# A change to a kernel

A Trainium2 kernel in raw Bass. Each change is traced through the code before it is run; then its result is given, and at the end why.

## The inputs

From the reference program:

~~~python
kernel_name = 'mk_recurrent_d2_jaxref_r8_9a9610'
~~~

The reference program's inputs, by name, type and shape:

~~~text
L0_attn_x: float32 [8, 512, 128]
L0_attn_W_dq: float32 [64, 128]
L0_attn_W_uq: float32 [128, 64]
L0_attn_W_dkv: float32 [64, 128]
L0_attn_W_uk: float32 [128, 64]
L0_attn_W_uv: float32 [128, 64]
L0_attn_W_o: float32 [128, 128]
L0_ffn_w1: float32 [8, 128, 64]
L0_ffn_b1: float32 [8, 64]
L0_ffn_w2: float32 [8, 64, 128]
L0_ffn_b2: float32 [8, 128]
L0_ffn_centroids: float32 [8, 128]
L0_ffn_w_route: float32 [8, 128]
L1_attn_Wk: float32 [64, 128]
L1_attn_bk: float32 [64]
L1_attn_Wv: float32 [128, 128]
L1_attn_bv: float32 [128]
L1_attn_Wq: float32 [64, 128]
L1_attn_bq: float32 [64]
L1_attn_gamma: float32 [128]
L1_attn_beta: float32 [128]
L1_ffn_weight: float32 [128, 128]
~~~

## The kernel

This version passes the check below. Parts that the changes do not touch are left out, as marked.

~~~python
from contextlib import ExitStack
import concourse.bass as bass
from concourse import mybir
ALU = mybir.AluOpType
ACT = mybir.ActivationFunctionType
F32 = mybir.dt.float32
BF16 = mybir.dt.bfloat16
AX_X = mybir.AxisListType.X
P = 128
HEADS, HD = 16, 8
EXPERTS, HID = 8, 64
DS = 64
VK = 128 + DS
LR = 0.01
LN_EPS = 1e-5
NORM_EPS = 1e-12
# ... lines 17 to 25 stand in the diff
UNITS = 10
ONES = 1 + 0x3F80 / 2 ** 23
LEVELS = 7
SQ = 32
# ... lines 30 to 32 left out
A_LOGIT, A_GT, A_M0, A_H, A_V = 3, 4, 5, 9, 13
# ... lines 34 to 44 left out
    return 17 + 3 * (c - 1)
def c0_u(c):
    return 15 if c == 0 else 18 + 3 * (c - 1)
def c0_s(c):
# ... lines 49 to 59 stand in the diff
}
LAST_PLAN = {
    (0, 0): ["last:zero_state", "c_y2"], (0, 1): ["c_r3"], (0, 2): ["gb0", "ln2_stats", "c_u3"], (0, 3): ["c_y3"], (0, 4): ["gb1"],
    (0, 5): ["ln2_norm", "c_out"], (0, 6): ["pv0", "gb2"], (0, 8): ["gb3"], (0, 9): ["pv1", "c_xn2t", "ln3_stats"],
# ... lines 64 to 70 left out
    (5, 5): ["c_u1", "last:c_ffn"], (5, 6): ["c_y1", "last:lev_a1"], (5, 7): ["c_r2", "last:lev_d1"], (5, 8): ["c_u2", "last:lev_a2"],
    (5, 9): ["prev:c_y2", "last:lev_d2"], (6, 0): ["prev:c_r3", "last:lev_a3"], (6, 1): ["prev:c_u3", "last:lev_d3", "last:lev_a4"],
    (6, 2): ["prev:c_y3", "last:lev_d4"], (6, 3): ["prev:c_out", "last:lev_a5"], (6, 4): ["last:lev_d5"], (6, 5): ["last:lev_a6"],
    (6, 6): ["last:lev_d6"], (6, 7): ["last:c_u0"], (6, 8): ["last:c_y0"], (6, 9): ["last:c_r1"], (7, 0): ["last:c_u1", "last:c_y1"],
# ... lines 75 to 82 stand in the diff
class SecondLayer:
    TILES3, TILES2 = 10, 5
    def __init__(self, tiles3, tiles2, vk, squares, small, banks):
        (self.xn2, self.hn, self.kq, up, self.invT, squares4, blocks,
# ... lines 87 to 97 left out
class Seq:
    def __init__(self, c):
        self.c, self.parity = c, c % 2
    def count(self, per, k):
        return self.c * per + k
# ... lines 103 to 108 stand in the diff
        return n - 3
    return n
def after(eng, sem, value):
    if value > 0:
        eng.wait_ge(sem, value)
def two_layers(nc, x_in, W_dq, W_uq, W_dkv, W_uk, W_uv, W_o, w1_in, b1_in, w2_in, b2_in, cent_in, route_in,
               Wk_in, bk_in, Wv_in, bv_in, Wq_in, bq_in, gamma_in, beta_in, sign_in, out):
    SEQS, TOK, D = x_in.shape
# ... lines 117 to 119 left out
    NC = EXPERTS * HID // P
    assert D == P and NT == 4 and SEQS == SEQUENCES and NC == 4
    with ExitStack() as ctx:
        def sb(name, shape, dt=F32):
            return ctx.enter_context(nc.sbuf_tensor(name, shape, dt))
# ... lines 125 to 128 left out
        ps_s = psum("ps_s", [P, 2, 512])
        ps_e = psum("ps_e", [P, 2, 512])
        ps_v = psum("ps_v", [P, 512])
        ps_a = psum("ps_a", [P, 512])
# ... lines 133 to 139 stand in the diff
        low_sq = sb("low_sq", [P, SQ])
        up_sq = sb("up_sq", [P, IN_SQUARE, SQ])
        strict = sb("strict", [P, P])
# ... lines 143 to 148 stand in the diff
        uqT = sb("uqT", [QL, P])
        oT = sb("oT", [P, P])
        wqeT = sb("wqeT", [P, P])
        keffT = sb("keffT", [KVL, P])
        veff = sb("veff", [KVL, P])
        w_q = sb("w_q", [P, P])
        w_k = sb("w_k", [P, P])
# ... lines 156 to 158 left out
        cent_ss = sb("cent_ss", [EXPERTS, 1])
        cent_sq = sb("cent_sq", [EXPERTS, P])
        cent_rn = sb("cent_rn", [EXPERTS, 2])
# ... lines 162 to 179 left out
        qst = [sb(f"qst{p}", [P, HEADS, TOK], BF16) for p in range(2)]
        kst = [sb(f"kst{p}", [P, HEADS, TOK], BF16) for p in range(2)]
# ... lines 182 to 190 left out
        rn = sb("rn", [P, NT])
        parts = [sb(n, [P, PARTS, TOK], BF16) for n in ("qparts", "kparts")]
# ... lines 193 to 225 left out
        small = [[None] + [sb(f"last_{n}{m}", [P, NT] + shape) for m in (1, 2)]
                 for n, shape in (("stats", [6]), ("mv", [2]), ("vare", []), ("rstd", []))]
        last = SecondLayer([t.rearrange("p a (x d) -> p (a x) d", d=P) for t in done[:SecondLayer.TILES3]],
                           [t.rearrange("p a c -> p (a c)") for t in done[SecondLayer.TILES3:SecondLayer.TILES3 + SecondLayer.TILES2]],
# ... lines 230 to 238 stand in the diff
        stats0 stats1 stats2 mv0 mv1 mv2 var0 var1 var2 rstd0 rstd1 rstd2 norm0 norm1 norm2
        ss_ready ssm_ready rn_ready hi_ready mid_ready parts_ready
        cos_ready top_ready keep_ready dlt_ready ex_ready gm_ready gsum_ready grec_ready gate_ready
        ghi_ready grest_ready gmid_ready gparts_ready gelu_ready tg_ready
        nm_ready mhi_ready mrest_ready mmid_ready mparts_ready
        rden_ready attg_ready x1_ready
        diag_ready dtmp_ready inv1_ready invt_ready pair_ready blocks_ready tf_ready syg_ready out_ready""".split()
        S = {n: sem(n) for n in names}
        second_names = """c0_filled c0_emptied c1_filled c1_emptied stats1 stats2 mv1 mv2 var1 var2 rstd1 rstd2 norm1 norm2
        diag_ready dtmp_ready inv1_ready invt_ready pair_ready blocks_ready tf_ready syg_ready out_ready stored""".split()
        body.S = S
        last.S = {n: sem("last_" + n) for n in second_names}
# ... lines 251 to 253 left out
        def half(t, lv, a):
            return t[:, :, :].rearrange("p i (n a w) -> p i n a w", a=2, w=1 << lv)[:, :, :, a, :]
        def half_bank(bank, lv, a):
            return bank[:, :].rearrange("p (i n a w) -> p i n a w", i=NT, a=2, w=1 << lv)[:, :, :, a, :]
        def bcast(ap, axis, n):
            ap = ap.unsqueeze(axis)
# ... lines 260 to 266 stand in the diff
                        if step < GROUPS:
                            unit(cur, nxt, step, u)
                        for name in plan.get((step, u), []):
                            of = second if name in PLAN_SECOND else nxt if name in PLAN_NEXT else \
                                cur if name in PLAN_CURRENT or name.startswith("last:") else \
                                older if name in PLAN_OLDER else prev
                            name = name.removeprefix("last:").removeprefix("prev:")
                            if of is not None and name in pieces:
                                if name in ("pv0", "pv1"):
                                    pieces[name](of, step)
                                elif name in ("pv2", "yt"):
                                    pieces[name](of, step - 1)
# ... lines 279 to 288 stand in the diff
                iteration(*(seqs[t - behind] if t >= behind else None for behind in range(5)))
            iteration(None, *seqs[:SEQS - 5:-1])
            iteration(None, None, *seqs[:SEQS - 4:-1], plan=LAST_PLAN)
        x_view = x_in.rearrange("b (i p) d -> b p i d", p=P)
# ... lines 293 to 309 left out
        def _(sp):
            sp.dma_start(xn[:, :, :], x_view[0]).then_inc(S["x_loaded"], 16)
            for dst, src in first_loads:
                sp.dma_start(dst, src).then_inc(S["first_loaded"], 16)
            for dst, src in loads:
                sp.dma_start(dst, src).then_inc(S["loaded"], 16)
# ... lines 316 to 321 stand in the diff
                after(sp, S["x1_ready"], b.count(1, 0))
                sp.dma_start(x_res[:, :, :], dram(x_view, b)).then_inc(S["res_loaded"], 16)
# ... lines 324 to 373 stand in the diff
            sp.wait_ge(last.S["stored"], 16)
        @block.gpsimd
        def _(pool):
            g = nc.gpsimd
            steps = [0]
            def chain(ins):
                steps[0] += 1
                ins.then_inc(S["mask_step"], 1)
                pool.wait_ge(S["mask_step"], steps[0])
            chain(g.memset(b2f[:, :], 0.0))
            chain(g.memset(vecs[:, :], 0.0))
            chain(g.memset(vkrow[:, :], 0.0))
            g.memset(halfpow[:, :], -0.5).then_inc(S["small_zeroed"], 1)
            chain(g.memset(ident[:, :], 0.0))
            chain(g.affine_select(out=ident[:, :], in_=ident[:, :], compare_op=ALU.not_equal, fill=1.0, base=0,
# ... lines 389 to 410 stand in the diff
            chain(g.memset(cand[:, :, :, :], -3e38))
# ... lines 412 to 417 stand in the diff
                    chain(g.memset(vaug[:, :, odd:HEADS:FILLS, FW * odd + HD:FW * odd + HD + 1], 1.0))
                chain(g.memset(pick[:, :, :], 0.0))
                for r in range(PARTS):
                    chain(g.affine_select(out=pick[:, :, :].rearrange("p c (a f) -> p c a f", a=2),
                                          in_=pick[:, :, :].rearrange("p c (a f) -> p c a f", a=2),
                                          compare_op=ALU.not_equal, fill=1.0, base=-EXPERTS * r,
                                          pattern=[[-2, NC], [-1, 2], [0, HID]], channel_multiplier=1))
                chain(g.memset(strict[:, :], 1.0))
                chain(g.affine_select(out=strict[:, :], in_=strict[:, :], compare_op=ALU.is_gt, fill=0.0, base=0,
                                      pattern=[[1, P]], channel_multiplier=-1))
# ... lines 428 to 431 left out
                chain(g.affine_select(out=low, in_=low, compare_op=ALU.is_equal, fill=0.0, base=-1,
                                      pattern=[[-2, P // 2]], channel_multiplier=1))
# ... lines 434 to 438 left out
                for lv in range(1, IN_SQUARE + 1):
# ... lines 440 to 443 left out
                    chain(g.affine_select(out=second, in_=second, compare_op=ALU.is_ge, fill=0.0, base=0,
                                          pattern=[[-2 * w, nb], [0, w]], channel_multiplier=1))
                    chain(g.affine_select(out=second, in_=second, compare_op=ALU.is_ge, fill=0.0, base=w - 1,
                                          pattern=[[2 * w, nb], [0, w]], channel_multiplier=-1))
# ... lines 448 to 452 left out
                pool.sem_inc(S["masks_ready"], 1)
            def ln_rstd(n, b):
                r, o = second_layer(b) if n else (body, b)
                pool.wait_ge(r.S[f"mv{n}"], o.count(NT, NT))
# ... lines 457 to 462 stand in the diff
                pool.wait_ge(S["mid_ready"], b.count(2, n + 1))
                g.tensor_tensor(parts[n][:, 2, :], rest[n], parts[n][:, 1, :], ALU.subtract).then_inc(S["parts_ready"], 1)
            def token_norms(b):
                pool.wait_ge(S["ss_ready"], b.count(NT, NT))
                g.tensor_scalar(ssm[:, :], ss[:, :], NORM_EPS * NORM_EPS, None, ALU.max).then_inc(S["ssm_ready"], 1)
                pool.wait_ge(S["ssm_ready"], b.count(1, 1))
                after(pool, S["cos_ready"], b.count(1, 0))
                g.tensor_tensor(rn[:, :], ssm[:, :], halfpow[:, :], ALU.pow).then_inc(S["rn_ready"], 1)
            def gates(b):
# ... lines 472 to 474 left out
                g.tensor_copy(rows(0), bcast(gate[:, :, :], 2, PARTS)).then_inc(S["ghi_ready"], 1)
                pool.wait_ge(S["ghi_ready"], b.count(1, 1))
                g.tensor_tensor(grest[:, :, :], gate[:, :, :], gparts[:, :, 0, 0:EXPERTS], ALU.subtract).then_inc(S["grest_ready"], 1)
                pool.wait_ge(S["grest_ready"], b.count(1, 1))
                g.tensor_copy(rows(1), bcast(grest[:, :, :], 2, PARTS)).then_inc(S["gmid_ready"], 1)
                pool.wait_ge(S["gmid_ready"], b.count(1, 1))
                g.tensor_tensor(rows(2), bcast(grest[:, :, :], 2, PARTS), rows(1), ALU.subtract).then_inc(S["gparts_ready"], 1)
            def m_parts(b, half):
                H = HALF_HEADS
                pool.wait_ge(S["nm_ready"], b.count(2, half + 1))
                if half or b.c > 0:
                    pool.wait_ge(S["a_filled"], b.count(A_FILLS, a_number(b, (A_M1 - A_FILLS, A_M0)[half]) + 1))
                g.tensor_copy(mparts[:, :, 0, 0:H], nm[:, :, :]).then_inc(S["mhi_ready"], 1)
                pool.wait_ge(S["mhi_ready"], b.count(2, half + 1))
                g.tensor_tensor(nmrest[:, :, :], nm[:, :, :], mparts[:, :, 0, 0:H], ALU.subtract).then_inc(S["mrest_ready"], 1)
                pool.wait_ge(S["mrest_ready"], b.count(2, half + 1))
                g.tensor_copy(mparts[:, :, 1, 0:H], nmrest[:, :, :]).then_inc(S["mmid_ready"], 1)
                pool.wait_ge(S["mmid_ready"], b.count(2, half + 1))
                g.tensor_tensor(mparts[:, :, 2, 0:H], nmrest[:, :, :], mparts[:, :, 1, 0:H], ALU.subtract).then_inc(S["mparts_ready"], 1)
            def x1_piece(b):
# ... lines 495 to 498 left out
                pool.wait_ge(S["res_loaded"], b.count(16, 16))
                after(pool, S["out_ready"], b.count(1, -1))
                g.tensor_tensor(x1[p][:, :, :], x_res[:, :, :], att[:, :, :], ALU.add).then_inc(S["x1_ready"], 1)
            def c_gram(b):
                r, o = second_layer(b)
                pool.wait_ge(r.S["diag_ready"], o.count(P // SQ, P // SQ))
                g.tensor_tensor(r.a_sq, r.diag, bcast(low_sq[:, :], 1, NT), ALU.mult).then_inc(r.S["dtmp_ready"], 1)
                pool.wait_ge(r.S["dtmp_ready"], o.count(1, 1))
                g.tensor_tensor(r.inv_sq, bcast(eye_sq[:, :], 1, NT), r.a_sq, ALU.subtract).then_inc(r.S["inv1_ready"], 1)
                g.tensor_tensor(r.pair_up[:, 0, :, :], r.diag, bcast(up_sq[:, 0, :], 1, NT), ALU.mult).then_inc(r.S["pair_ready"], 1)
# ... lines 509 to 511 left out
            def c_out(b):
# ... lines 513 to 517 left out
                after(pool, r.S["stored"], o.count(16, 0))
                g.tensor_tensor(r.out_sb[:, :, :], x1[b.parity][:, :, :], r.syg[:, :, :], ALU.add).then_inc(r.S["out_ready"], 1)
            def zero_state(b):
                pool.wait_ge(S["e_filled"], b.count(GROUPS * UNITS, 0))
# ... lines 522 to 531 stand in the diff
            pe.wait_ge(S["const_ready"], 1)
            pe.wait_ge(S["first_loaded"], FIRST_LOADED)
            done = [0]
            def prep(ins):
                done[0] += 1
                ins.then_inc(S["prep_pe"], 1)
            def ready(n):
                pe.wait_ge(S["prep_out"], n)
# ... lines 540 to 548 left out
            ready(7)
            prep(mm(ps_a[:, 0:P], nat["dkv"][:, :], keffT[:, :], start=True, stop=True))
            ready(8)
# ... lines 552 to 558 stand in the diff
                prep(tr(ps_s[:, 0, 0:P], nat["wv"][:, :], ident[:, :]))
                prep(tr(ps_s[:, 1, 0:P], nat["sg"][:, :], ident[:, :]))
                prep(mm(ps_e[:, 0, 0:VK], ones_row[:, :], vkrow[:, :], start=True, stop=True))
                ready(17)
                prep(tr(ps_e[:, 1, 0:2 * EXPERTS], rw[:, :], ident[0:2 * EXPERTS, 0:2 * EXPERTS]))
# ... lines 564 to 570 stand in the diff
                r, o = second_layer(b)
                after(pe, r.S["c0_emptied"], o.count(C0_FILLS, n))
            def c1_fill(b, n):
                r, o = second_layer(b)
                after(pe, r.S["c1_emptied"], o.count(C1_FILLS, n))
            def tok(i):
                return slice(i * P, (i + 1) * P)
            def xnt(b):
# ... lines 579 to 583 left out
            def qk(b, n):
                a_fill(b, A_Q + n)
                mm(ps_a[:, :], (w_q, w_k)[n][:, :], xnT[b.parity][:, :], start=True, stop=True).then_inc(S["a_filled"], 1)
# ... lines 587 to 591 left out
            def logits(b):
# ... lines 593 to 596 left out
            def gt(b):
# ... lines 598 to 607 left out
            def gb(b, c):
                a_fill(b, A_GB + c)
                mm(ps_a[:, :], pick[:, c, :], gT[:, :], start=True, stop=True).then_inc(S["a_filled"], 1)
            def out_piece(b):
                a_fill(b, A_OUT)
                pe.wait_ge(S["b2_ready"], PARTS)
                for i in range(NT):
                    for c in range(NC):
                        mm(ps_a[:, tok(i)], hid[:, c, tok(i)], w2s[:, c, :], start=(i == 0 and c == 0), stop=False,
                           skip_group_check=True)
                    last = mm(ps_a[:, tok(i)], gT[:, tok(i)], b2s[:, :], start=False, stop=True, skip_group_check=True)
                last.then_inc(S["a_filled"], 1)
            def m_rows(b, half):
                a_fill(b, (A_M0, A_M1)[half])
                pe.wait_ge(S["mparts_ready"], b.count(2, half + 1))
# ... lines 623 to 626 left out
            def unit(cur, nxt, grp, u):
# ... lines 628 to 631 left out
            def e_unit(b, grp, u):
                q, k = qst[b.parity], kst[b.parity]
                bank = u % 2
                after(pe, S["e_emptied"], b.count(GROUPS * UNITS, UNITS * grp + u - 1))
                if grp % 2 == 0 and u == 0:
                    pe.wait_ge(S["mrow_loaded"], b.count(32, 8 * grp + 16))
# ... lines 638 to 641 left out
                else:
                    step = 384 if u < 8 else 256
                    diag = ps_e[:, bank, :].rearrange("p (a c) -> p a c", c=P)[:, 0:step // P + 1:step // P, :]
# ... lines 645 to 651 stand in the diff
                q, k = qst[b.parity], kst[b.parity]
# ... lines 653 to 670 stand in the diff
                    after(pe, S["v_emptied"], b.count(2 * FILLS, 2 * (grp // FILLS)))
                    if grp == 0:
                        pe.wait_ge(S["v_ready"], b.count(1, 1))
                        pe.wait_ge(S["a_emptied"], b.count(A_FILLS, a_number(b, A_V) + 1))
                pe.wait_ge(S["e_emptied"], b.count(GROUPS * UNITS, UNITS * grp + (4, 8, 10)[piece]))
# ... lines 676 to 682 left out
            def yt(b, grp):
                if grp % FILLS < FILLS - 1:
                    return
                pe.wait_ge(S["v_emptied"], b.count(2 * FILLS, 2 * (grp // FILLS) + 1))
# ... lines 687 to 703 left out
            def c_kt(b):
# ... lines 705 to 707 left out
                mm(r.ps_c0[:, :], wkT[:, :], r.hT[:, :], start=True, stop=True).then_inc(r.S["c0_filled"], 1)
            def c_qt(b):
                r, o = second_layer(b)
                c1_fill(b, C1_QT)
                mm(r.ps_c1[:, :], wqT[:, :], r.hT[:, :], start=True, stop=True).then_inc(r.S["c1_filled"], 1)
# ... lines 713 to 740 left out
            def lev_a(b, lv):
# ... lines 742 to 751 left out
                else:
                    pe.wait_ge(r.S["blocks_ready"], blocks_moved(b))
                    for i in range(NT):
                        last = mm(r.ps_c0[H:P, H * i:H * i + H], r.gram[0:H, i, H:P], r.inv_lo[0:H, i, :], start=True, stop=True,
                                  skip_group_check=True)
# ... lines 757 to 760 left out
            def lev_d(b, lv):
# ... lines 762 to 774 left out
                else:
                    for i in range(NT):
                        last = mm(r.ps_c1[0:H, H * i:H * i + H], r.a_hi[H:P, i, :], r.invT[H:P, i, H:P], start=True, stop=True,
                                  skip_group_check=True)
# ... lines 779 to 785 left out
            def c_r(b, c):
                r, o = second_layer(b)
                c0_fill(b, c0_r(c))
                mm(r.ps_c0[:, 0:P], r.kT[:, tok(c)], r.state[:, :], start=True, stop=True).then_inc(r.S["c0_filled"], 1)
# ... lines 790 to 797 left out
            def c_y(b, c):
# ... lines 799 to 807 left out
                else:
                    mm(r.ps_c0[:, 0:P], r.vk[:, c, VK - P:VK], r.u_sb[:, :], start=True, stop=True).then_inc(r.S["c0_filled"], 1)
            pieces = {"xnt": xnt, "q": lambda b: qk(b, 0), "k": lambda b: qk(b, 1), "v": v, "logits": logits, "gt": gt,
# ... lines 811 to 824 left out
        def _(act):
            af = nc.scalar.activation
            copy = nc.scalar.copy
            sqrt_hd = float(HD) ** 0.5
            act.wait_ge(S["first_loaded"], FIRST_LOADED)
            af(cent_sq[:, :], nat["cent"][:, :], ACT.Square, accum_out=cent_ss[:, :]).then_inc(S["cent_ss_ready"], 1)
# ... lines 831 to 850 stand in the diff
                prep(9, wvk[:, P:P + DS], ps_c0[:, 0:DS])
                prep(10, wqT[:, DS:P], ps_c1[:, 0:DS])
                prep(11, vecT[:, :], ps_v[:, 0:NC + 4])
                act.wait_ge(S["prep_out"], 12)
                nc.scalar.mul(bq_lr[:, :], vecT[:, NC + 3:NC + 4], LR).then_inc(S["prep_out"], 1)
                prep(12, wvk[:, 0:P], ps_s[:, 0, 0:P])
                act.wait_ge(S["prep_pe"], 13)
                af(sgT[:, :], ps_s[:, 1, 0:P], ACT.Sign).then_inc(S["prep_sign"], 1)
                act.wait_ge(S["prep_sign"], 1)
                nc.scalar.mul(sgT[:, :], sgT[:, :], 0.5).then_inc(S["prep_out"], 1)
                prep(14, vkbias[:, :], ps_e[:, 0, 0:VK])
                act.wait_ge(S["cent_rn_ready"], 1)
                nc.scalar.mul(rw[0:EXPERTS, :], nat["cent"][:, :], cent_rn[:, 1:2]).then_inc(S["prep_out"], 1)
# ... lines 864 to 872 left out
            def xnt(b):
                a_full(b, A_XNT)
                copy(xnT[b.parity][:, :], ps_a[:, :]).then_inc(S["a_emptied"], 1)
                after(act, S["rn_ready"], b.count(1, 0))
                for i in range(NT):
# ... lines 878 to 884 stand in the diff
                after(act, S["pv_used"], b.count(3 * GROUPS, 0))
                by_turn = ps_a[:, :].rearrange("p (i h t d) -> p i h t d", i=NT, t=FILLS, d=HD)
                copy(vaug[:, :, 0:HEADS:FILLS, 0:HD], by_turn[:, :, :, 0, :]).then_inc(S["v_ready"], 1)
                copy(vaug[:, :, 1:HEADS:FILLS, FW:FW + HD], by_turn[:, :, :, 1, :]).then_inc(S["a_emptied"], 1)
            def gates(b):
                act.wait_ge(S["dlt_ready"], b.count(1, 1))
                af(ex[:, :, :], dlt[:, :, :], ACT.Exp).then_inc(S["ex_ready"], 1)
            def gt(b):
                a_full(b, A_GT)
                copy(gT[:, :], ps_a[:, :].bitcast(BF16)[0:MAXROW, 0:TOK]).then_inc(S["a_emptied"], 1)
            def h(b, c):
                a_full(b, A_H + c)
                after(act, S["gelu_ready"], b.count(1, 0))
                af(hid[:, c, :], ps_a[:, :], ACT.Identity, bias=vecT[:, c:c + 1]).then_inc(S["a_emptied"], 1)
            def gelu(b):
                act.wait_ge(S["a_emptied"], b.count(A_FILLS, a_number(b, A_H + NC)))
                af(hid[:, :, :], hid[:, :, :], ACT.Gelu).then_inc(S["gelu_ready"], 1)
            def out_piece(b):
                a_full(b, A_OUT)
                af(tG[:, :], ps_a[:, :], ACT.Tanh).then_inc(S["tg_ready"], 1)
            def m_rows(b, half):
                a_full(b, (A_M0, A_M1)[half])
                after(act, S["mscratch_written"], b.count(32, 16 * half))
                copy(mrow[:, :], ps_a[:, :].bitcast(BF16)[0:PARTS * 32, 0:TOK]).then_inc(S["a_emptied"], 1)
            def unit(cur, nxt, grp, u):
                if cur is None:
                    return
                act.wait_ge(S["e_filled"], cur.count(GROUPS * UNITS, UNITS * grp + u + 1))
                if u in (0, 4, 8):
                    after(act, S["pv_used"], cur.count(3 * GROUPS, 3 * (grp - 1) + u // 4 + 1))
                af(prob[:, u, :], ps_e[:, u % 2, :], ACT.Exp).then_inc(S["e_emptied"], 1)
            def pv(b, grp):
                if grp != FILLS - 1:
                    return
                act.wait_ge(S["pv_used"], b.count(3 * GROUPS, 3 * grp + 3))
# ... lines 920 to 924 left out
            def c_ht(b):
                r, o = second_layer(b)
                c1_full(b, C1_HT)
                af(r.hT[:, :], r.ps_c1[:, :], ACT.Identity, bias=vecT[:, NC + 1:NC + 2], scale=vecT[:, NC:NC + 1]).then_inc(r.S["c1_emptied"], 1)
# ... lines 929 to 932 left out
            def c_qt(b):
                r, o = second_layer(b)
                c1_full(b, C1_QT)
                af(r.qT[:, :], r.ps_c1[:, :], ACT.Identity, bias=bq_lr[:, :], scale=LR).then_inc(r.S["c1_emptied"], 1)
# ... lines 937 to 957 left out
            def c_ffn(b):
# ... lines 959 to 961 left out
                af(r.tF[:, :], r.ps_c1[:, :], ACT.Tanh).then_inc(r.S["tf_ready"], 1)
# ... lines 963 to 966 left out
            pieces = {"xnt": xnt, "q": lambda b: split_hi(b, 0), "k": lambda b: split_hi(b, 1), "v": v, "gates": gates, "gt": gt,
# ... lines 968 to 972 left out
            for lv in range(1, LEVELS):
                pieces[f"lev_a{lv}"] = lambda b, lv=lv: lev_a(b, lv)
            pieces[f"lev_d{IN_SQUARE}"] = lev_d
            run(act, pieces, unit, prepare)
# ... lines 977 to 994 stand in the diff
                dve.wait_ge(S["prep_out2"], 2)
                vec.tensor_copy(b2p[:, 0, :], b2r[:, 0, :]).then_inc(S["prep_out2"], 1)
                dve.wait_ge(S["prep_out2"], 3)
                vec.tensor_tensor(b2r[:, 1, :], b2r[:, 0, :], b2p[:, 0, :], ALU.subtract).then_inc(S["prep_out2"], 1)
                dve.wait_ge(S["prep_out2"], 4)
                vec.tensor_copy(b2p[:, 1, :], b2r[:, 1, :]).then_inc(S["prep_out2"], 1)
                dve.wait_ge(S["prep_out2"], 5)
                vec.tensor_tensor(b2p[:, 2, :], b2r[:, 1, :], b2p[:, 1, :], ALU.subtract).then_inc(S["prep_out2"], 1)
                dve.wait_ge(S["prep_out2"], 6)
                for r in range(PARTS):
                    vec.tensor_copy(b2s[QUAD * r:QUAD * (r + 1), :], b2p[QUAD * r:QUAD * (r + 1), r, :]).then_inc(S["b2_ready"], 1)
                dve.wait_ge(S["const_ready"], 4)
                dve.wait_ge(S["prep_out"], PREP_OUT)
            def settle():
                dve.wait_ge(S["masks_ready"], 1)
# ... lines 1010 to 1017 left out
            def ln_stats(n, b):
                r, o = second_layer(b) if n else (body, b)
                if n == 0:
                    dve.wait_ge(S["x_loaded"], o.count(16, 16))
# ... lines 1022 to 1044 left out
            def split_rest(b, n):
                dve.wait_ge(S["hi_ready"], b.count(2, n + 1))
                after(dve, S["parts_ready"], b.count(2, 0))
                vec.tensor_tensor(rest[n], ps_a[:, :], parts[n][:, 0, :], ALU.subtract).then_inc(S["a_emptied"], 1)
            def logits(b):
# ... lines 1050 to 1058 left out
            def gates(b):
# ... lines 1060 to 1082 left out
            def unit(cur, nxt, mgrp, u):
                if nxt is None:
                    return
                i, keys, hds = S_UNIT[u]
# ... lines 1087 to 1089 left out
                h0 = head_of(mgrp, hds[0])
# ... lines 1091 to 1102 left out
            def yt(b, grp):
                fill = grp // FILLS
# ... lines 1105 to 1135 left out
            def lev_d(b, lv):
                r, o = second_layer(b)
                H = P // 2
                def bank(t, rows, width):
                    return t[rows, 0:NT * width].rearrange("p (i c) -> p i c", c=width)
                if lv <= IN_SQUARE:
                    c0_full(b, c0_d(lv))
                    vec.tensor_tensor(r.inv_sq, r.inv_sq, bank(r.ps_c0, slice(0, P), SQ), ALU.subtract).then_inc(r.S["c0_emptied"], 1)
# ... lines 1144 to 1149 left out
                elif lv == IN_SQUARE + 1:
                    c0_full(b, c0_d(lv))
                    rows = slice(SQ, 2 * SQ)
                    vec.tensor_scalar(r.inv_lo[rows, :, 0:SQ], bank(r.ps_c0, rows, SQ), -1.0, None, ALU.mult).then_inc(r.S["c0_emptied"], 1)
                    c1_full(b, c1_dt(lv))
                    rows = slice(0, SQ)
                    vec.tensor_scalar(r.invT[rows, :, SQ:2 * SQ], bank(r.ps_c1, rows, SQ), -1.0, None, ALU.mult).then_inc(r.S["invt_ready"], 1)
                    rows = slice(H, H + SQ)
                    vec.tensor_scalar(r.invT[rows, :, H + SQ:P], bank(r.ps_c1, rows, SQ), -1.0, None, ALU.mult).then_inc(r.S["c1_emptied"], 1)
                else:
                    c1_full(b, c1_dt(lv))
                    vec.tensor_scalar(r.invT[0:H, :, H:P], bank(r.ps_c1, slice(0, H), H), -1.0, None, ALU.mult).then_inc(r.S["c1_emptied"], 1)
# ... lines 1162 to 1172 left out
            def c_y(b, c):
# ... lines 1174 to 1180 left out
                else:
                    c1_full(b, C1_Y)
                    after(dve, r.S["syg_ready"], o.count(1, 0))
                    vec.tensor_tensor(r.sy[:, :, :], r.ps_c1[:, :].rearrange("p (i d) -> p i d", i=NT), r.xn2[:, :, :], ALU.add)\
# ... lines 1185 to 1191 stand in the diff
                pieces[f"c_r{c}"] = lambda b, c=c: c_r(b, c)
                pieces[f"c_y{c}"] = lambda b, c=c: c_y(b, c)
            for lv in range(1, LEVELS):
                pieces[f"lev_d{lv}"] = lambda b, lv=lv: lev_d(b, lv)
# ... lines 1196 to 1198 left out
S_UNIT = [(i, (P * i, P * i + P), (0, 1, 2, 3)) for i in range(4)] + [
# ... lines 1200 to 1223 left out
~~~

## The check

Each version is built for the chip and then run in the instruction-level simulator with its race detector on. The run must end, and the outputs must be finite and agree with the reference within bounds. A version can fail by a data race, a semaphore race, a deadlock, NaN or inf, wrong values, a read of memory that it has not written, or a refusal by the build. The simulator fills memory that was never written with NaN and refuses most reads of bytes that still belong to an earlier tile.

## Change 1, to the kernel above

~~~diff
--- before.py
+++ after.py
@@ -17,9 +17,10 @@
 NEG = -1e30
 PARTS = 3
 QUAD = 32
+STACK_DMAS, WRITE_DMAS = 4, 6
 PAIRS = PARTS * PARTS * HD
-FINE = 32
 MAXROW = 96
+SROWS = PAIRS + PARTS
 HALF_HEADS = 8
 GROUPS, GH = 4, 4
 FILLS, FH, FW = 2, 8, 16
@@ -49,11 +50,12 @@
     return 16 if c == 0 else 19 + 3 * (c - 1)
 PLAN = {
     (0, 0): ["c_y2"], (0, 1): ["c_r3", "gb0"], (0, 2): ["ln2_stats", "c_u3"], (0, 3): ["c_y3"], (0, 4): ["gb1", "ln2_norm"],
+    (0, 5): ["rn"],
     (0, 6): ["pv0", "c_xn2t", "ln3_stats", "c_out", "gb2"], (0, 7): ["ln3_norm"], (0, 8): ["gb3"], (0, 9): ["pv1", "c_ht"],
     (1, 0): ["load_x", "c_kt", "c_qt", "m_rows1"], (1, 1): ["c_vk", "out"], (1, 2): ["c_gram", "pv2"], (1, 3): ["logits"],
     (1, 4): ["yt", "c_ffn", "gates"], (1, 5): ["lev_a1"], (1, 6): ["pv0"], (1, 7): ["lev_d1"], (1, 8): ["gt"],
-    (1, 9): ["pv1", "lev_a2"], (2, 0): ["ln1_stats", "lev_d2", "m_parts0"], (2, 2): ["ln1_norm", "lev_a3", "pv2"], (2, 3): ["lev_d3"],
-    (2, 4): ["yt", "m_rows0", "zero"], (2, 5): ["lev_a4", "xnt"], (2, 6): ["pv0", "q", "lev_d4"], (2, 8): ["lev_a5", "k"],
+    (1, 9): ["pv1", "lev_a2"], (2, 0): ["ln1_stats", "lev_d2", "m_parts0"], (2, 2): ["ln1_rstd", "ln1_norm", "lev_a3", "pv2"], (2, 3): ["lev_d3"],
+    (2, 4): ["yt", "m_rows0"], (2, 5): ["lev_a4", "xnt"], (2, 6): ["pv0", "q", "lev_d4"], (2, 8): ["lev_a5", "k"],
     (2, 9): ["pv1", "lev_d5"], (3, 0): ["stacks0", "h0"], (3, 1): ["lev_a6"], (3, 2): ["h1", "lev_d6", "pv2"], (3, 3): ["c_u0"],
     (3, 4): ["h2", "yt", "c_y0"], (3, 5): ["c_r1"], (3, 6): ["pv0", "c_u1"], (3, 7): ["c_y1", "h3"], (3, 8): ["c_r2"],
     (3, 9): ["pv1", "c_u2"], (4, 0): ["m_parts1", "gelu", "stacks1"], (4, 1): ["pv2"], (4, 2): ["v"], (4, 3): ["yt", "x1"],
@@ -75,8 +77,9 @@
     (7, 1): ["last:c_r2"], (7, 2): ["last:c_u2"], (7, 3): ["last:c_y2"], (7, 4): ["last:c_r3"], (7, 5): ["last:c_u3"],
     (7, 6): ["last:c_y3"], (7, 7): ["last:c_out"],
 }
-PLAN_SECOND = ("load_x", "ln1_stats", "ln1_norm", "xnt", "q", "k", "stacks0", "stacks1", "zero")
-PLAN_NEXT = ("logits", "gates", "gt", "h0", "h1", "h2", "h3", "gelu", "v", "m_parts0", "m_rows0", "m_parts1")
+HEAD = ("load_x", "ln1_stats", "ln1_rstd", "ln1_norm", "xnt", "q", "k")
+PLAN_SECOND = ("load_x", "ln1_stats", "ln1_rstd", "ln1_norm", "xnt", "q", "k", "stacks0", "stacks1")
+PLAN_NEXT = ("rn", "logits", "gates", "gt", "h0", "h1", "h2", "h3", "gelu", "v", "m_parts0", "m_rows0", "m_parts1")
 PLAN_OLDER = ("c_y2", "c_r3", "c_u3", "c_y3", "c_out")
 PLAN_CURRENT = ("gb0", "gb1", "gb2", "gb3", "out", "pv0", "pv1", "pv2", "yt", "x1", "m_rows1", "zero_state")
 SEQUENCES = 8
@@ -103,6 +106,10 @@
 def head_of(grp, hh):
     return FH * (grp // FILLS) + FILLS * hh + grp % FILLS
 def a_number(b, n):
+    if b.c == 1 and n < 0:
+        return n - 3
+    if b.c == 0 and A_LOGIT <= n < A_H:
+        return n + 3
     if b.c == 0 and n < 0:
         return n - A_XNT
     if b.c == SEQUENCES - 1 and n >= A_H:
@@ -133,7 +140,6 @@
         ps_c0 = psum("ps_c0", [P, 512])
         ps_c1 = psum("ps_c1", [P, 512])
         ident = sb("ident", [P, P])
-        coarse = sb("coarse", [TOK // FINE - 1, 2, TOK], BF16)
         identb = sb("identb", [P, P], BF16)
         negmask = sb("negmask", [P, P], BF16)
         eye_sq = sb("eye_sq", [P, SQ])
@@ -143,6 +149,7 @@
         pick = sb("pick", [MAXROW, NC, P], BF16)
         halfpow = sb("halfpow", [P, 4])
         ones_row = sb("ones_row", [1, P])
+        ones_bf = sb("ones_bf", [PARTS, TOK], BF16)
         nat = {n: sb("nat_" + n, s) for n, s in (
             ("dq", [QL, P]), ("uq", [P, QL]), ("dkv", [KVL, P]), ("uk", [P, KVL]), ("uv", [P, KVL]), ("o", [P, P]),
             ("wk", [DS, P]), ("wv", [P, P]), ("wq", [DS, P]), ("sg", [P, P]), ("cent", [EXPERTS, P]))}
@@ -230,9 +237,10 @@
                            parts[0][:, :, :].rearrange("p r q -> p (r q)").bitcast(F32).rearrange("p (i d) -> p i d", i=NT),
                            [rest[1][:, P * n:P * n + P] for n in range(3)], small, (ps_s[:, 0, :], ps_s[:, 1, :]))
         max_scratch = nc.dram_tensor("max_scratch", (PARTS * 32, TOK), BF16).ap()
-        scratch = nc.dram_tensor("split_scratch", (2, PARTS, P, TOK), BF16).ap()
-        names = """const_ready mask_step loaded prep_pe prep_out prep_out2 prep_sign small_zeroed b2_ready stack_zeroed0 stack_zeroed1
-        first_loaded cent_ss_ready cent_rn_ready masks_ready coarse_ready coarse_loaded
+        q_scratch = nc.dram_tensor("q_scratch", (2, HD, PARTS, HEADS, TOK), BF16).ap()
+        k_scratch = nc.dram_tensor("k_scratch", (2, PARTS, HD, HEADS, TOK), BF16).ap()
+        names = """const_ready mask_step loaded ones_ready ones_loaded prep_pe prep_out prep_out2 prep_sign small_zeroed b2_ready
+        first_loaded cent_ss_ready cent_rn_ready masks_ready
         x_loaded res_loaded scratch_written stack_loaded0 stack_loaded1 mscratch_written mrow_loaded stored
         a_filled a_emptied c0_filled c0_emptied c1_filled c1_emptied pv_used yt_filled v_emptied v_ready
         s_filled s_emptied e_filled e_emptied
@@ -260,7 +268,7 @@
             shape = list(ap.shape)
             shape[axis] = n
             return ap.to_broadcast(shape)
-        def run(eng, pieces, unit, prepare=None, settle=None):
+        def run(eng, pieces, unit, prepare=None, settle=None, before_scores=None):
             def iteration(second, nxt, cur, prev, older, plan=PLAN):
                 for step in range(1 + max(at[0] for at in plan)):
                     for u in range(UNITS):
@@ -279,10 +287,19 @@
                                 else:
                                     pieces[name](of)
             seqs = [Seq(c) for c in range(SEQS)]
-            iteration(seqs[0], None, None, None, None)
+            def head(b, names):
+                for name in names:
+                    if name in pieces:
+                        pieces[name](b)
+            head(seqs[0], HEAD + ("rn_first",))
             if prepare is not None:
                 prepare()
-            iteration(seqs[1], seqs[0], None, None, None)
+            head(seqs[1], HEAD[:1])
+            head(seqs[0], ("stacks0", "stacks1"))
+            head(seqs[1], HEAD[1:] + ("stacks0", "stacks1"))
+            if before_scores is not None:
+                before_scores()
+            iteration(None, seqs[0], None, None, None)
             if settle is not None:
                 settle()
             for t in range(2, SEQS):
@@ -316,6 +333,9 @@
             sp.wait_ge(S["small_zeroed"], 1)
             for dst, src in zero_loads:
                 sp.dma_start(dst, src).then_inc(S["loaded"], 16)
+            sp.wait_ge(S["ones_ready"], 1)
+            for p in range(2):
+                sp.dma_start(kst[p][PAIRS:SROWS, :, :], bcast(ones_bf[:, :], 1, HEADS)).then_inc(S["ones_loaded"], 16)
             def dram(view, b):
                 return view[b.c]
             def load_residual(b):
@@ -324,50 +344,40 @@
             def load_x(b):
                 if b.c == 0:
                     return
-                after(sp, S["parts_ready"], b.count(2, 0))
+                sp.wait_ge(S["parts_ready"], b.count(2, -1))
                 sp.dma_start(xn[:, :, :], dram(x_view, b)).then_inc(S["x_loaded"], 16)
-            def coarse_rows(b):
-                if b.c < 2:
-                    n = TOK // FINE - 1
-                    sp.wait_ge(S["coarse_ready"], 2)
-                    sp.wait_ge(S[f"stack_zeroed{b.c}"], 2)
-                    for m, stack in enumerate((qst, kst)):
-                        sp.dma_start(stack[b.c][PAIRS:PAIRS + n, :, :], coarse[:, m:m + 1, :].to_broadcast([n, HEADS, TOK]))\
-                            .then_inc(S["coarse_loaded"], 16)
             def write_parts(b, n):
-                after(sp, S["stack_loaded1"], b.count(192, 0))
-                sp.wait_ge(S["parts_ready"], b.count(2, n + 1))
-                sp.dma_start(scratch[n].rearrange("r s q -> s r q"), parts[n][:, :, :]).then_inc(S["scratch_written"], 16)
+                after(sp, S["stack_loaded1"], 16 * b.count(STACK_DMAS, -STACK_DMAS))
+                for r, ready in enumerate(("hi_ready", "mid_ready", "parts_ready")):
+                    sp.wait_ge(S[ready], b.count(2, n + 1))
+                    to = (q_scratch[b.parity][:, r], k_scratch[b.parity][r])[n]
+                    sp.dma_start(to.rearrange("d h q -> h d q"), parts[n][:, r, :]).then_inc(S["scratch_written"], 16)
             def load_stacks(b, half):
                 heads = slice(HALF_HEADS * half, HALF_HEADS * (half + 1))
                 span = slice(HALF_HEADS * TOK * half, HALF_HEADS * TOK * (half + 1))
                 loaded = S[f"stack_loaded{half}"]
-                sp.wait_ge(S[f"stack_zeroed{b.parity}"], 3)
                 after(sp, S["e_filled"], b.count(GROUPS * UNITS, GROUPS * UNITS * (half - 3) // 2))
-                sp.wait_ge(S["scratch_written"], b.count(32, 32))
-                q_rows = scratch[0].rearrange("r (d h) q -> (r d) (h q)", d=HD)[:, span]
-                k_rows = scratch[1].rearrange("r (d h) q -> (r d) (h q)", d=HD)[:, span]
+                sp.wait_ge(S["scratch_written"], 16 * b.count(WRITE_DMAS, WRITE_DMAS))
+                q_rows = q_scratch[b.parity].rearrange("d r h q -> (d r) (h q)")[:, span]
+                k_rows = k_scratch[b.parity].rearrange("s d h q -> (s d) (h q)")[:, span]
                 n3 = PARTS * HD
                 for s in range(PARTS):
                     sp.dma_start(qst[b.parity][n3 * s:n3 * s + n3, heads, :].rearrange("p h q -> p (h q)"), q_rows,
                                  max_dma_last_dim=4096).then_inc(loaded, 16)
-                    for r in range(PARTS):
-                        lo = n3 * s + HD * r
-                        sp.dma_start(kst[b.parity][lo:lo + HD, heads, :].rearrange("p h q -> p (h q)"), k_rows[HD * s:HD * s + HD, :],
-                                     max_dma_last_dim=4096).then_inc(loaded, 16)
+                sp.dma_start(kst[b.parity][0:PAIRS, heads, :].rearrange("p h q -> p (h q)"), bcast(k_rows, 1, PARTS)).then_inc(loaded, 16)
             def m_rows(b, half):
                 sp.wait_ge(S["a_emptied"], b.count(A_FILLS, a_number(b, (A_M0, A_M1)[half]) + 1))
                 after(sp, S["mrow_loaded"], b.count(32, 16 * half))
                 sp.dma_start(max_scratch, mrow[:, :]).then_inc(S["mscratch_written"], 16)
                 sp.wait_ge(S["mscratch_written"], b.count(32, 16 * half + 16))
-                sp.dma_start(qst[b.parity][MAXROW:MAXROW + PARTS, HALF_HEADS * half:HALF_HEADS * (half + 1), :].rearrange("r h q -> r (h q)"),
+                sp.dma_start(qst[b.parity][PAIRS:SROWS, HALF_HEADS * half:HALF_HEADS * (half + 1), :].rearrange("r h q -> r (h q)"),
                              max_scratch.rearrange("(r h) q -> r h q", r=PARTS)[:, 0:HALF_HEADS, :].rearrange("r h q -> r (h q)"),
                              max_dma_last_dim=4096).then_inc(S["mrow_loaded"], 16)
             def c_out(b):
                 r, o = second_layer(b)
                 sp.wait_ge(r.S["out_ready"], o.count(1, 1))
                 sp.dma_start(dram(out_view, b), r.out_sb[:, :, :]).then_inc(r.S["stored"], 16)
-            run(sp, {"zero": coarse_rows, "gb0": load_residual, "load_x": load_x, "q": lambda b: write_parts(b, 0), "k": lambda b: write_parts(b, 1),
+            run(sp, {"gb0": load_residual, "load_x": load_x, "q": lambda b: write_parts(b, 0), "k": lambda b: write_parts(b, 1),
                      "stacks0": lambda b: load_stacks(b, 0), "stacks1": lambda b: load_stacks(b, 1),
                      "m_rows0": lambda b: m_rows(b, 0), "m_rows1": lambda b: m_rows(b, 1), "c_out": c_out}, lambda *a: None)
             sp.wait_ge(body.S["stored"], 16 * (SEQS - 1))
@@ -389,22 +399,11 @@
                                   pattern=[[-1, P]], channel_multiplier=1))
             chain(g.tensor_copy(identb[:, :], ident[:, :]))
             chain(g.memset(ones_row[:, :], 1.0))
+            g.memset(ones_bf[:, :], 1.0).then_inc(S["ones_ready"], 1)
             g.memset(body.state, 0.0).then_inc(S["const_ready"], 1)
             chain(g.memset(negmask[:, :], 0.0))
             chain(g.affine_select(out=negmask[:, :], in_=negmask[:, :], compare_op=ALU.is_ge, fill=NEG, base=0,
                                   pattern=[[-1, P]], channel_multiplier=1))
-            chain(g.memset(coarse[:, 0, :], NEG))
-            chain(g.memset(coarse[:, 1, :], 1.0))
-            g.affine_select(out=coarse[:, 0, :], in_=coarse[:, 0, :], compare_op=ALU.is_gt, fill=0.0, base=FINE,
-                            pattern=[[-1, TOK]], channel_multiplier=FINE).then_inc(S["coarse_ready"], 1)
-            pool.wait_ge(S["coarse_ready"], 1)
-            blocks = coarse[:, 1, :].rearrange("p (n w) -> p n w", w=FINE)
-            g.affine_select(out=blocks, in_=blocks, compare_op=ALU.is_equal, fill=0.0, base=-1,
-                            pattern=[[1, TOK // FINE], [0, FINE]], channel_multiplier=-1).then_inc(S["coarse_ready"], 1)
-            pool.wait_ge(S["coarse_ready"], 2)
-            pool.wait_ge(S["cent_ss_ready"], 1)
-            chain(g.tensor_scalar(cent_rn[:, 0:1], cent_ss[:, :], NORM_EPS * NORM_EPS, None, ALU.max))
-            g.tensor_tensor(cent_rn[:, 1:2], cent_rn[:, 0:1], halfpow[0:EXPERTS, 0:1], ALU.pow).then_inc(S["cent_rn_ready"], 1)
             for n, t in enumerate((wkT[:, 0:DS], wqT[:, 0:DS])):
                 g.memset(t, 0.0).then_inc(S["const_ready"], 1)
                 pool.wait_ge(S["const_ready"], n + 2)
@@ -412,6 +411,10 @@
             chain(g.memset(mparts[:, :, :, :], 0.0))
             chain(g.memset(gparts[:, :, :, :], 0.0))
             g.memset(gT[:, :], 0.0).then_inc(S["const_ready"], 1)
+            def centroids():
+                pool.wait_ge(S["cent_ss_ready"], 1)
+                chain(g.tensor_scalar(cent_rn[:, 0:1], cent_ss[:, :], NORM_EPS * NORM_EPS, None, ALU.max))
+                g.tensor_tensor(cent_rn[:, 1:2], cent_rn[:, 0:1], halfpow[0:EXPERTS, 0:1], ALU.pow).then_inc(S["cent_rn_ready"], 1)
             def masks():
                 chain(g.memset(vaug[:, :, :, :], 0.0))
                 for odd in range(FILLS):
@@ -457,6 +460,8 @@
                 g.tensor_scalar(r.vare[n][:, :], r.mv[n][:, :, 1], LN_EPS, None, ALU.add).then_inc(r.S[f"var{n}"], 1)
                 pool.wait_ge(r.S[f"var{n}"], o.count(1, 1))
                 g.tensor_tensor(r.rstd[n][:, :], r.vare[n][:, :], halfpow[:, :], ALU.pow).then_inc(r.S[f"rstd{n}"], 1)
+                if n == 0 and b.c == 0:
+                    centroids()
             def split_rest(n, b):
                 pool.wait_ge(S["a_emptied"], b.count(A_FILLS, a_number(b, A_Q + n) + 1))
                 g.tensor_copy(parts[n][:, 1, :], rest[n]).then_inc(S["mid_ready"], 1)
@@ -522,10 +527,10 @@
                 g.memset(last.state, 0.0)
                 g.memset(last.invT, 0.0)
                 g.memset(last.inv_lo, 0.0).then_inc(last.S["blocks_ready"], 1)
-            run(pool, {"ln1_norm": lambda b: ln_rstd(0, b), "ln2_norm": lambda b: ln_rstd(1, b), "ln3_norm": lambda b: ln_rstd(2, b),
-                       "q": lambda b: split_rest(0, b), "k": lambda b: split_rest(1, b), "xnt": token_norms, "gates": gates,
+            run(pool, {"ln1_rstd": lambda b: ln_rstd(0, b), "ln2_norm": lambda b: ln_rstd(1, b), "ln3_norm": lambda b: ln_rstd(2, b),
+                       "q": lambda b: split_rest(0, b), "k": lambda b: split_rest(1, b), "rn_first": token_norms, "rn": lambda b: token_norms(b) if b.c > 0 else None, "gates": gates,
                        "m_parts0": lambda b: m_parts(b, 0), "m_parts1": lambda b: m_parts(b, 1), "x1": x1_piece, "c_gram": c_gram, "c_out": c_out,
-                       "zero_state": zero_state}, lambda *a: None, masks)
+                       "zero_state": zero_state}, lambda *a: None, before_scores=masks)
         @block.tensor
         def _(pe):
             mm, tr = nc.tensor.matmul, nc.tensor.transpose
@@ -552,7 +557,7 @@
             def prepare():
                 pe.wait_ge(S["const_ready"], 4)
                 pe.wait_ge(S["loaded"], LOADED)
-                pe.wait_ge(S["coarse_loaded"], 32)
+                pe.wait_ge(S["ones_loaded"], 32)
                 prep(tr(ps_c0[:, 0:DS], nat["wk"][:, :], ident[0:DS, 0:DS]))
                 prep(tr(ps_c1[:, 0:DS], nat["wq"][:, :], ident[0:DS, 0:DS]))
                 prep(tr(ps_v[:, 0:NC + 4], vecs[:, :], ident[0:NC + 4, 0:NC + 4]))
@@ -564,7 +569,6 @@
                 ready(PREP_OUT)
             def settle():
                 pe.wait_ge(S["masks_ready"], 1)
-                pe.wait_ge(S["coarse_loaded"], 64)
             def a_fill(b, n):
                 after(pe, S["a_emptied"], b.count(A_FILLS, a_number(b, n)))
             def c0_fill(b, n):
@@ -645,7 +649,7 @@
                 mm(diag, negmask[:, :], bcast(identb[:, :], 1, len(todo)), start=True, stop=False, skip_group_check=True)
                 for hh, j, at in todo:
                     hd = head_of(grp, hh)
-                    last = mm(ps_e[:, bank, at:at + TOK - P * j], k[:, hd, tok(j)], q[:, hd, P * j:TOK],
+                    last = mm(ps_e[:, bank, at:at + TOK - P * j], k[0:SROWS, hd, tok(j)], q[0:SROWS, hd, P * j:TOK],
                               start=False, stop=True, skip_group_check=True)
                 last.then_inc(S["e_filled"], 1)
             def s_unit(b, grp, u):
@@ -653,18 +657,16 @@
                 bank = u % 2
                 after(pe, S["s_emptied"], b.count(GROUPS * UNITS, UNITS * grp + u - 1))
                 if grp % 2 == 0 and u == 0:
-                    pe.wait_ge(S[f"stack_loaded{grp // 2}"], b.count(192, 192))
+                    pe.wait_ge(S[f"stack_loaded{grp // 2}"], 16 * b.count(STACK_DMAS, STACK_DMAS))
                 i, keys, hds = S_UNIT[u]
                 for n, hh in enumerate(hds):
                     w = keys[1] - keys[0]
                     hd = head_of(grp, hh)
-                    last = mm(ps_s[:, bank, w * n:w * (n + 1)], q[0:MAXROW, hd, tok(i)], k[0:MAXROW, hd, keys[0]:keys[1]],
+                    last = mm(ps_s[:, bank, w * n:w * (n + 1)], q[0:PAIRS, hd, tok(i)], k[0:PAIRS, hd, keys[0]:keys[1]],
                               start=(n == 0), stop=True, skip_group_check=True)
                 if u < NT:
-                    for lo in range(0, P, FINE):
-                        last = mm(ps_s[lo:lo + FINE, bank, :].rearrange("p (a c) -> p a c", a=GH)[:, :, lo:lo + FINE],
-                                  identb[0:FINE, 0:FINE], bcast(negmask[0:FINE, 0:FINE], 1, GH), start=False, stop=True,
-                                  skip_group_check=True)
+                    last = mm(ps_s[:, bank, :].rearrange("p (a c) -> p a c", a=GH), identb[:, :], bcast(negmask[:, :], 1, GH),
+                              start=False, stop=True, skip_group_check=True)
                 last.then_inc(S["s_filled"], 1)
             def pv(b, grp, piece):
                 if piece == 0:
@@ -831,20 +833,15 @@
             def prep(n, dst, src, scale=None):
                 act.wait_ge(S["prep_pe"], n)
                 (copy(dst, src) if scale is None else nc.scalar.mul(dst, src, scale)).then_inc(S["prep_out"], 1)
-            perm = lambda w: w.rearrange("c (h d) -> c d h", d=HD)
-            perm_out = lambda w: w.rearrange("c (d h) -> c d h", d=HD)
             prep(1, uqT[:, :], ps_a[0:QL, 0:P])
             prep(2, oT[:, :], ps_c0[:, 0:P])
             prep(3, wqeT[:, :], ps_c1[:, 0:P])
-            prep(4, perm_out(w_q[:, :]), perm(ps_a[:, 0:P]), 1.0 / sqrt_hd)
+            prep(4, w_q[:, :], ps_a[:, 0:P], 1.0 / sqrt_hd)
             prep(5, veff[:, :], ps_c0[0:KVL, 0:P])
             prep(6, keffT[:, :], ps_c1[0:KVL, 0:P])
             prep(7, w_v[:, :], ps_c0[:, 0:P])
-            prep(8, perm_out(w_k[:, :]), perm(ps_a[:, 0:P]))
+            prep(8, w_k[:, :], ps_a[:, 0:P])
             def prepare():
-                for stack in (qst, kst):
-                    af(stack[1][64:P, :, :].bitcast(F32), ident[64:P, 0:1].unsqueeze(2).to_broadcast([64, HEADS, TOK // 2]),
-                       ACT.Copy, scale=0.0).then_inc(S["stack_zeroed1"], 1)
                 act.wait_ge(S["loaded"], LOADED)
                 act.wait_ge(S["const_ready"], 4)
                 prep(9, wkT[:, DS:P], ps_c0[:, 0:DS])
@@ -878,7 +875,7 @@
                     af(tG[:, i * P:(i + 1) * P], xn[:, i, :], ACT.Square, accum_out=ss[:, i:i + 1]).then_inc(S["ss_ready"], 1)
             def split_hi(b, n):
                 a_full(b, A_Q + n)
-                after(act, S["scratch_written"], b.count(32, 0))
+                after(act, S["scratch_written"], 16 * b.count(WRITE_DMAS, 0))
                 copy(parts[n][:, 0, :], ps_a[:, :]).then_inc(S["hi_ready"], 1)
             def v(b):
                 a_full(b, A_V)
@@ -977,18 +974,7 @@
         @block.vector
         def _(dve):
             vec = nc.vector
-            def zero_rows(stack, p):
-                vec.memset(stack[p][64:P, :, :].bitcast(F32), 0.0).then_inc(S[f"stack_zeroed{p}"], 1)
-            def ones_rows(p):
-                dve.wait_ge(S[f"stack_zeroed{p}"], 2)
-                vec.memset(kst[p][MAXROW:MAXROW + PARTS, :, :].bitcast(F32), ONES).then_inc(S[f"stack_zeroed{p}"], 1)
-            zero_rows(qst, 0)
-            def zero_piece(b):
-                if b.c == 0:
-                    zero_rows(kst, 0)
             def prepare():
-                ones_rows(0)
-                ones_rows(1)
                 dve.wait_ge(S["loaded"], LOADED)
                 vec.tensor_scalar(w2s[:, :, :], w2s[:, :, :], 0.5, None, ALU.mult).then_inc(S["prep_out2"], 1)
                 vec.tensor_scalar(b2r[:, 0, :], b2f[:, :], 0.5, None, ALU.mult).then_inc(S["prep_out2"], 1)
@@ -1185,7 +1171,7 @@
                         .then_inc(r.S["c1_emptied"], 1)
             pieces = {"ln1_stats": lambda b: ln_stats(0, b), "ln2_stats": lambda b: ln_stats(1, b), "ln3_stats": lambda b: ln_stats(2, b),
                       "ln1_norm": lambda b: ln_norm(0, b), "ln2_norm": lambda b: ln_norm(1, b), "ln3_norm": lambda b: ln_norm(2, b),
-                      "q": lambda b: split_rest(b, 0), "k": lambda b: split_rest(b, 1), "logits": logits, "gates": gates, "zero": zero_piece,
+                      "q": lambda b: split_rest(b, 0), "k": lambda b: split_rest(b, 1), "logits": logits, "gates": gates,
                       "out": out_piece, "m_parts0": lambda b: m_parts(b, 0), "m_parts1": lambda b: m_parts(b, 1), "pv2": pv, "yt": yt, "c_vk": c_vk, "c_gram": c_gram, "c_ffn": c_ffn}
             for c in range(NC):
                 pieces[f"gb{c}"] = lambda b, c=c: gb(b, c)
~~~

### Trace

1. Hunks in order.
- Constants: FINE goes; STACK_DMAS=4, WRITE_DMAS=6 and SROWS=72+3=75 arrive.
- PLAN: "rn" at (0,5), "ln1_rstd" at (2,2), "zero" dropped.
- PLAN_SECOND and PLAN_NEXT follow; HEAD is new.
- `a_number`: two shifts of 3, for sequences 0 and 1.
- SBUF: `coarse` out, `ones_bf` [3,512] in.
- DRAM: `q_scratch` and `k_scratch`, two parities each. Semaphores `ones_ready`, `ones_loaded` in; `stack_zeroed*`, `coarse_*` out.
- `run`: heads of sequences 0 and 1 go ahead of the first score iteration; `before_scores` is new.
- SP: ones DMA, `load_x` threshold, `write_parts`, `load_stacks`, `m_rows` rows 72:75.
- Pool: coarse masks out, `centroids` moved, masks later, `rn` split.
- PE: row ranges 0:75 and 0:72, full diagonal mask, new wait counts.
- ACT: head permutation and zeroing out. DVE: zero and ones pieces out.

2. Does the stack layout still give all nine products? `q_rows` is "d r h q -> (d r)", so block s of `qst` has row 24s+3d+r holding part r of dim d. `bcast(k_rows, 1, PARTS)` has shape [24,3,4096], row 3(8s+d)+r = 24s+3d+r holding part s of dim d. The rows pair correctly. The weights lose their permutation and `to.rearrange("d h q -> h d q")` takes partition 8h+d, which is natural order. Element counts match (16·8·512 = 128·512; 72·4096 = 24·3·4096); whether the builder wants equal ranks is not shown.

3. Are unwritten rows read? s_unit reads 0:72, all written by the four DMAs. e_unit reads 0:75: `qst` 72:75 come from `m_rows`, guarded by `mrow_loaded`; `kst` 72:75 come from the ones DMA, guarded by `pe.wait_ge(S["ones_loaded"], 32)`. The removed zeroing of 64:P is no longer needed. Nothing here reads NaN.

4. Mask. `negmask[p,f]` is NEG for f>p. In s_unit, identity stationary gives out[m,n]=negmask[m,n], NEG for key>query, over [128,4,128], one bank. The n==0 matmul has start=True and clears the bank's bits; the other heads overwrite their columns, and the mask matmul with start=False adds, as the Trainium skill's PSUM page states. e_unit already masks a full 128 diagonal. The values hold. `negmask` is written before `const_ready` reaches 4, on which PE's prepare waits.

5. `a_number`. Old order of bank fills: XNT, Q, K of sequence 0 at 0,1,2, then 3,4,5 for logits, gt, m0, then the next XNT at 6. New order puts sequence 1's head at 3,4,5 (n-3) and sequence 0's logits, gt, m0 at 6,7,8 (n+3); H stays at 9. That agrees. One caller differs: `m_parts` for c=1, half 0 passes `A_M1 - A_FILLS`, which is negative, so its wait drops by 3 and no longer covers fill M1 of sequence 0. Is `mparts` then overwritten early? Pool first waits `nm_ready` for sequence 1, half 0, made by DVE after its units through (1,9); PE issues those of (1,1) to (1,9) after m_rows1 at (1,0), and PE matmuls complete in program order. The weakened wait is covered.

6. Pool and ACT order. `centroids` follows ln_rstd(0), before ACT prepare needs `cent_rn_ready`; ACT incremented `cent_ss_ready` at its start, so no cycle. `rn_first` waits `ss_ready`, produced by ACT's xnt(0). For sequence 1, `rn` at (0,5) of the t=2 iteration waits `cos_ready`≥1 from logits(0), one iteration earlier; xnt(2) at (2,5) then finds `rn_ready`≥2. Masks run before scores; `vaug` is written by ACT's v only after gt, which depends on pool's gates after the masks. No deadlock shows.

7. `load_x(1)` waits parts_ready ≥ 1. The q split follows ACT's Squares and PE's transposes of `xn`, both earlier on their queues, so `xn` is free. `split_hi` waits 96·c on `scratch_written`, ahead of the new writes.

8. `stack_loaded` in steady state. For sequence c≥2, SP issues stacks(c) after write_parts(c), which waits `hi_ready` for c. ACT's copy follows PE's qk(c) at (2,6) of the iteration where nxt=c-1. On PE, s_unit(c-1) has by then waited `stack_loaded0` and, at step 2 u=0, `stack_loaded1` for 64c. So the previous group's increments were seen before new ones are issued.

9. Is that also so for the first two sequences? The new `run` gives SP: `head(seqs[0], ("stacks0", "stacks1"))`, then `head(seqs[1], HEAD[1:] + ("stacks0", "stacks1"))`, all before `iteration(None, seqs[0], ...)`. SP issues 4 DMAs on `stack_loaded0` and 4 on `stack_loaded1` for sequence 0. Then write_parts(1) waits 16·(4·1-4)=0 on `stack_loaded1`, plus hi, mid and parts of sequence 1. These come from PE's qk(1), now in the head, before any s_unit. load_stacks(1) waits `e_filled` at negative counts, hence nothing, and `scratch_written` ≥ 192. No printed wait looks at `stack_loaded0/1` before SP issues the next 4 DMAs on each.

10. The consumer: s_unit(0, grp 0, u=0) waits `stack_loaded0` ≥ 16·4 = 64, and grp 2 waits `stack_loaded1` ≥ 64. By then up to 8 DMAs, 128 increments, may have been issued on each semaphore. The skill's DMA page says completion is not FIFO per issuing engine and that two DMAs in flight sharing one semaphore let a wait pass on the later one's increments. So by the count alone 64 can be reached with, say, three DMAs of sequence 0 and one q block of sequence 1. The old program avoided this, since stacks(1) sat behind qk(1) at (2,6), after both waits. Does latency exclude it? The head of sequence 1 takes longer than a load, but that is time, not order.

11. Could an unseen PE line wait for it? The omitted PE lines 628-631 and the printed prepare hold no visible `stack_loaded` wait; printed s_unit holds the only one on PE. SP's later ≥64 at write_parts(2) comes after m_rows of sequence 0, which trail PE's waits.

12. Weighing. Layout, mask, bank numbering and rows close. The one open place is the wait for 64 in s_unit(0), which increments of sequence 1's loads can meet. It is expected that the detector reports it as a semaphore race at the first score unit, with values probably right in the timed run. The remaining doubt is whether the detector treats DMAs of one queue as ordered.

Verdict before the run: it fails with a semaphore race (chance of passing: 36 in 100).

### Result

The version failed with a semaphore race.

~~~text
SemaphoreRace: SP (I-124) increments semaphore 118:stack_loaded0 from 64 to 80 and is not ordered after PE (I-1130)'s wait for it >= 64, which can be met by SP (I-102) (incremented it to 16), SP (I-103) (incremented it to 32), SP (I-104) (incremented it to 48), SP (I-105) (incremented it to 64) and also by SP (I-103) (incremented it to 32), SP (I-104) (incremented it to 48), SP (I-105) (incremented it to 64) and this update: on hardware the wait may pass after either.
~~~

## Trying a fix

Steps 9 and 10 found it. I-102 to I-105 are likely sequence 0's four half-0 loads and I-124 one of sequence 1's, lifting `stack_loaded0` past 64. SP must see each half's earlier loads finish before issuing more; `stack_loaded1` has the same gap.

~~~diff
--- before.py
+++ after.py
@@ -358,4 +358,5 @@
                 loaded = S[f"stack_loaded{half}"]
                 after(sp, S["e_filled"], b.count(GROUPS * UNITS, GROUPS * UNITS * (half - 3) // 2))
+                after(sp, loaded, 16 * b.count(STACK_DMAS, 0))
                 sp.wait_ge(S["scratch_written"], 16 * b.count(WRITE_DMAS, WRITE_DMAS))
                 q_rows = q_scratch[b.parity].rearrange("d r h q -> (d r) (h q)")[:, span]
~~~

For sequence 1 SP now waits for 64 on each half's semaphore, so every increment past 64 is ordered after those that PE's wait counts. The wait depends only on DMAs SP already issued, so it adds no cycle, and counts stay the same. It also covers the half-0 scratch reads before sequence 2 rewrites that parity. What remains is a hidden fault elsewhere in the reordered heads, such as the weakened `m_parts` wait. Chance of passing: 82 in 100.

The patched version passed the check.

The pass confirms that ordering sequence 1's loads after sequence 0's on each half's semaphore closes the race; the patched version was not run on a chip. The added wait cures the fault for both halves. It gives up the overlap of one half's loads for sequences 0 and 1. The forecast's "weakened `m_parts` wait" does not exist: `A_M1 - A_FILLS` is 1, and `a_number` shifts only negative numbers for sequence 1.

## Why change 1 failed

The deciding rule is on the Trainium skill's DMA page: completion is not FIFO per issuing engine, and when two DMAs in flight share a semaphore, a wait for the first can pass on increments of the second. When a wait is for DMAs in flight, an increment that it does not count is safe only if it is ordered after the wait or after the increments that the wait counted.

The passing kernel shared the semaphores too. There `write_parts` waited `b.count(192, 0)`, and sequence 1's `q` came at (2, 6), after PE's score units had waited for both halves.

No chip run is shown.

The trace in hindsight. The forecast before the first run was right, and steps 9 and 10 decided it.

Step 9 has a false detail: "load_stacks(1) waits `e_filled` at negative counts". For c = 1 the counts are 40-60 = -20 for half 0 and 40-40 = 0 for half 1. Neither emits a wait, so the finding stands.

Step 11 rests on left-out PE lines 628-631; the result settles that doubt. Step 12's doubt whether one queue's DMAs count as ordered is settled as well: the checker does not take their semaphore increments as coming in the order of issue.

Step 5 calls `A_M1 - A_FILLS` negative, which the printed plan contradicts. `m_rows1` at (1, 0) and `out` at (1, 1) are the last `ps_a` fills before `logits` at (1, 3), and `A_LOGIT` is 3, so the number is 1. `a_number` leaves it alone, the wait still covers fill M1 of sequence 0, and the step's conclusion stands without its detour.

The patched version passed with the stack layout, mask and bank numbering of steps 2 to 5 unchanged, which agrees with their conclusions, though no run tested any of those hunks alone.

To carry over. When loads for a second buffer slot are hoisted ahead of the first slot's consumer, check whether both slots raise one DMA semaphore and whether the issuing queue waits until the consumer's wait has passed or the first slot's loads have all landed.
